# A change to a kernel

A Trainium2 kernel in raw Bass. Each change is traced through the code before it is run; then its result is given, and at the end why.

## The inputs

From the reference program:

~~~python
kernel_name = 'mk_seq_postln_d2_jaxref_r8_5086c0'
~~~

The reference program's inputs, by name, type and shape:

~~~text
L0_attn_x: float32 [16, 256, 128]
L0_attn_log_A: float32 [128, 32]
L0_attn_B_w: float32 [32, 128]
L0_attn_B_b: float32 [32]
L0_attn_C_w: float32 [32, 128]
L0_attn_C_b: float32 [32]
L0_attn_D_skip: float32 [128]
L0_attn_dt_w: float32 [128, 128]
L0_attn_dt_b: float32 [128]
L0_ffn_w_freq_real: float32 [128, 128]
L0_ffn_w_freq_imag: float32 [128, 128]
L0_ffn_bias: float32 [128]
L1_attn_xk: float32 [4, 128, 128]
L1_attn_xv: float32 [4, 128, 128]
L1_attn_time_decay: float32 [128, 1]
L1_attn_time_first: float32 [128, 1]
L1_attn_time_mix_k: float32 [1, 1, 128]
L1_attn_time_mix_v: float32 [1, 1, 128]
L1_attn_time_mix_r: float32 [1, 1, 128]
L1_attn_Wk: float32 [128, 128]
L1_attn_Wv: float32 [128, 128]
L1_attn_Wr: float32 [128, 128]
L1_attn_Wo: float32 [128, 128]
L1_ffn_w_gate: float32 [352, 128]
L1_ffn_w_up: float32 [352, 128]
L1_ffn_w_down: float32 [128, 352]
~~~

## The kernel

This version passes the check below. Parts that the changes do not touch are left out, as marked.

~~~python
from contextlib import ExitStack
import numpy as np
import concourse.bass as bass
from concourse import mybir
F32 = mybir.dt.float32
BF16 = mybir.dt.bfloat16
I32 = mybir.dt.int32
ALU = mybir.AluOpType
ACT = mybir.ActivationFunctionType
AX = mybir.AxisListType
P = 128
BATCH, SEQ = 16, 256
ROWS = BATCH * SEQ
CH = 512
NCH = ROWS // CH
SPC = CH // SEQ
TPC = CH // P
NST = 32
DL = P // NST
NG = P // DL
QD = 4
FF = 352
FT = 88
NFT = FF // FT
FCH = [(0, 128), (128, 128), (256, 96)]
QB = 16
PAD = SEQ + 1
CREDIT = 2
LN_EPS = 1e-5
K_CLAMP, K_EPS = 60.0, 1e-8
EXP_MASK = 0x7F800000
HALF_DOWN = 1.0 - 2.0 ** -24
MAGIC = 1.5 * 2.0 ** 22
(V_DTB, V_BB, V_CB, V_D1, V_DECAY, V_FIRST, V_MK, V_MV, V_MR, V_LOGA) = range(10)
NV = 9 + NG
(W_DT, W_FR, W_FI, W_COS, W_SIN, W_NSIN, W_COSN, W_NSINN, W_ID, W_K, W_V, W_R, W_O) = range(13)
NW = 13
WQN = 2 * NFT * P + FF
NB = 4
NH = 8
HB = 4
NU = 3
G_NORM2, G_NORM1 = 12, 14
LAG = 6
VP_A, VP_W, VP_Z = 5, 23, 33
def ready(c):
    return c + (1 + CREDIT)
def free(c):
    return c + (CREDIT - 1)
def build(nc, xT, vecs, mats, bcw, bias, wq_in, sel_in, red_in, out):
    with ExitStack() as ctx:
        def sb(name, shape, dt=F32):
            return ctx.enter_context(nc.sbuf_tensor(name, shape, dt))
        def sem(name):
            return ctx.enter_context(nc.semaphore(name))
# ... lines 56 to 62 left out
        mat = sb("mat", [P, NW, P])
# ... lines 64 to 73 left out
        wq = sb("wq", [P, WQN])[:, :]
        late = sb("late", [P, 2 * FF + 3 * P])
        wgT, wuT = late[:, 0:FF], late[:, FF:2 * FF]
        wdT = late[:, 2 * FF:].rearrange("p (j d) -> p j d", d=P)
# ... lines 78 to 85 left out
        ARENA = 26 * CH
        arena = sb("arena", [P, ARENA])
        top = [0]
        def work(n):
            a = arena[:, top[0]:top[0] + n]
            top[0] += n
            assert top[0] <= ARENA, top[0]
            return a
# ... lines 94 to 100 left out
        parts = [[part3[i // 3][k][:, i % 3, :] for k in range(2)] for i in range(6)]
# ... lines 102 to 104 left out
        top[0] = 0
        av = [work(CH) for _ in range(NB)]
        ub = [work(CH) for _ in range(NB)]
        hh = [work(CH) for _ in range(NH)]
        pp = [work(CH) for _ in range(NH)]
        sT = work(CH)
        xr2 = work(CH)
        top[0] = 0
        kc = [work(SPC * PAD) for _ in range(2)]
        kv = [work(SPC * PAD) for _ in range(2)]
        kve = [work(CH) for _ in range(2)]
        vc = [work(CH) for _ in range(2)]
        skv = work(SPC * PAD); sk = work(SPC * PAD)
        wkv = work(CH); wk = work(CH); rec = work(CH)
        th = [work(CH) for _ in range(2)]
        o1 = work(CH)
        oT = work(CH)
        top[0] = 0
        x3 = [work(CH) for _ in range(2)]
        xn = work(CH); xp = work(CH); xs = work(CH); xq = work(CH)
        xam = work(CH // QB); xsc = work(CH // QB); xri = work(CH // QB)
        xqT = [work(CH) for _ in range(2)]
        hth = [work(FF) for _ in range(HB)]
        hv = [work(FF) for _ in range(HB)]
        hn = [work(FF) for _ in range(HB)]
        hp = [work(FF) for _ in range(HB)]
        hs = [work(FF) for _ in range(HB)]
        ham = [work(FF // QB) for _ in range(HB)]
        hsc = [work(FF // QB) for _ in range(HB)]
        hri = [work(FF // QB) for _ in range(HB)]
        hqT = [work(3 * P) for _ in range(2)]
        UBANK = (2, 3, 4)
        WBANK = (4, 5, 7)
        bank = [ctx.enter_context(nc.psum_tensor(f"bank{i}", [P, CH], F32)) for i in range(8)]
        s_vec = sem("vec_loaded"); s_mat = sem("mats_loaded"); s_x = sem("x_loaded")
        s_wq = sem("ffn_weights_loaded"); s_sel = sem("selectors_loaded")
        s_out = sem("out_stored")
        s_vprep = sem("vector_prep")
        s_aprep = sem("scalar_prep")
        s_gprep = sem("gpsimd_prep")
        s_pprep = sem("tensor_prep")
        a_mm = sem("a_products")
        a_abs = sem("a_softplus")
        a_ln = sem("a_log")
        a_bc = sem("a_bc_out")
        a_rl = sem("a_relu")
        a_dt = sem("a_dt")
        a_u = sem("a_u")
        a_hi = sem("a_split_scalar")
        a_rd = sem("a_rest_dt")
        a_ru = sem("a_rest_u")
        a_mv = [sem(f"a_parts_moved{k}") for k in range(2)]
        a_sp = sem("a_parts_spread")
        b_dt = sem("b_dt_spread"); b_u = sem("b_u_spread")
        b_a = sem("b_decay"); b_ub = sem("b_drive")
        b_h = sem("b_state"); b_p = sem("b_read"); b_red = sem("b_reduced")
        b_yT = sem("b_y_out"); b_tr = sem("b_rows_ready"); b_rows = sem("b_rows_out")
        chunk_sems = {}
        def csem(name):
            chunk_sems[name] = sem(name)
            return chunk_sems[name]
        n_st = [sem(f"norm{i}_partial") for i in range(4)]
        n_mv = [csem(f"norm{i}_moments") for i in range(4)]
        n_ve = [csem(f"norm{i}_var_eps") for i in range(4)]
        n_rs = [csem(f"norm{i}_rstd") for i in range(4)]
        n_x = [csem(f"norm{i}_applied") for i in range(4)]
        f_tr = csem("x1_transposed"); f_ev = csem("x1_transposed_out"); f_mm = csem("fourier_product")
# ... lines 172 to 181 left out
        def az(c):
            return rows[:, bass.ds(c * TPC, TPC), :]
        def az_flat(c):
            return az(c).rearrange("p t d -> p (t d)")
        block = ctx.enter_context(nc.Block())
        spill = nc.dram_tensor("part_spill", (P, 2, 3, ROWS), BF16, kind="Internal").ap()
        @block.sync
        def _(sp):
# ... lines 190 to 192 left out
            sp.dma_start(bcm[:, :, :], bcw).then_inc(s_mat, 16)
            sp.dma_start(mat[:, :, :], mats).then_inc(s_mat, 16)
            sp.dma_start(xt[:, :], xT).then_inc(s_x, 16)
            sp.dma_start(wq, wq_in).then_inc(s_wq, 16)
            sp.dma_start(rows[0:96, 0:8, :], sel_in).then_inc(s_sel, 16)
            sp.dma_start(red[:, :], red_in).then_inc(s_sel, 16)
# ... lines 199 to 224 left out
        def _(pool):
# ... lines 226 to 232 left out
            def split_u(c, k):
                x = xt[:, bass.ds(c * CH, CH)]
                pool.wait_ge(a_dt, ready(c))
                pool.nop(nofuse=True)
                nc.gpsimd.tensor_tensor(uu[k], dtt[k], x, ALU.mult).then_inc(a_u, 1)
                pool.wait_ge(a_hi, 4 * c + 2)
                pool.wait_ge(a_u, c + 1)
                nc.gpsimd.tensor_tensor(ru[k], uu[k], parts[3][k], ALU.subtract).then_inc(a_ru, 1)
                pool.wait_ge(a_hi, 4 * c + 4)
                pool.wait_ge(a_ru, 2 * c + 1 + 2 * CREDIT)
                nc.gpsimd.tensor_tensor(parts[5][k], ru[k], parts[4][k], ALU.subtract).then_inc(a_ru, 1)
            pool.wait_ge(s_x, 16)
            with pool.Fori(0, NCH - 1, 2) as c:
                for k in range(2):
                    pool.wait_ge(a_mv[k], c * 16 + 16)
# ... lines 248 to 251 left out
            def read(c, g):
                pool.wait_ge(b_h, c * NG + (g + 1 + NH))
                pool.wait_ge(b_red, c * NG + (g + 1))
                pool.nop(nofuse=True)
                nc.gpsimd.tensor_tensor(pp[g % NH], hh[g % NH], crep[:, bass.ds(c * CH, CH)],
                                        ALU.mult).then_inc(b_p, 1)
            def rsqrt(i, c):
                pool.wait_ge(n_ve[i], ready(c))
                nc.gpsimd.tensor_tensor(rstd[:, i, :], ves[:, i, :], nhalf[:, :], ALU.pow).then_inc(n_rs[i], 1)
            def chunk(c, before=True, before2=True):
                for g in range(NG):
                    read(c, g)
                    if g == G_NORM2 + 1 and before2:
                        rsqrt(1, c - 2)
                    if g == G_NORM1 + 1 and before:
                        rsqrt(0, c - 1)
            chunk(0, False, False)
            chunk(1, True, False)
            with pool.Fori(2, NCH) as c:
                chunk(c)
            rsqrt(1, NCH - 2)
            rsqrt(0, NCH - 1)
            rsqrt(1, NCH - 1)
            def seqs(a):
                return a.rearrange("p (s t) -> p s t", s=SPC)
            def key_value(c, k):
                pool.wait_ge(r_kc, ready(c))
                pool.wait_ge(r_vc, ready(c))
                pool.wait_ge(r_skv, free(c))
                pool.wait_ge(r_kve, free(c))
                nc.gpsimd.tensor_tensor(seqs(kv[k])[:, :, 1:PAD], seqs(vc[k]), seqs(kc[k])[:, :, 1:PAD],
                                        ALU.mult).then_inc(r_kv, 1)
            def rwkv(c, k, last=False):
                pool.wait_ge(r_kve, ready(c))
                pool.wait_ge(r_skv, ready(c))
                pool.wait_ge(r_o1, c + CREDIT)
                nc.gpsimd.tensor_tensor(seqs(wkv), seqs(kve[k]), seqs(skv)[:, :, 0:SEQ], ALU.add).then_inc(r_wkv, 1)
                if not last:
                    key_value(c + 1, 1 - k)
                pool.wait_ge(r_rc, ready(c))
                pool.wait_ge(r_o1, ready(c))
                pool.wait_ge(r_mm, c + CREDIT)
                nc.gpsimd.tensor_tensor(oT, o1, rec, ALU.mult).then_inc(r_oT, 1)
            key_value(0, 0)
            rwkv(0, 0)
            with pool.Fori(1, NCH - 2, 2) as c:
                for k in range(2):
                    rsqrt(2, c + k - 1)
                    rwkv(c + k, 1 - k)
            rsqrt(2, NCH - 2)
            rwkv(NCH - 1, 1, last=True)
            rsqrt(2, NCH - 1)
            def blocks(a):
                return a.rearrange("p (b e) -> p b e", e=QB)
            def spread(s):
                return s.unsqueeze(2).to_broadcast([P, s.shape[1], QB])
            def norm_x(c, k):
                pool.wait_ge(x_am, ready(c))
                pool.wait_ge(x_s, c + CREDIT)
                nc.gpsimd.tensor_tensor(blocks(xn), blocks(x3[k]), spread(xri), ALU.mult).then_inc(x_n, 1)
            def quant_x(c):
                pool.wait_ge(x_s, ready(c))
                nc.gpsimd.tensor_tensor(xs, xs, xp, ALU.subtract).then_inc(x_qs, 1)
                pool.wait_ge(x_qs, ready(c))
                pool.wait_ge(x_tr, c + CREDIT)
                nc.gpsimd.tensor_tensor(blocks(xq), blocks(xs), spread(xsc), ALU.mult).then_inc(x_q, 1)
            def norm_h(c, t):
                pool.wait_ge(h_am, c * (3 * TPC) + (3 * t + 3))
                pool.wait_ge(h_s, c * TPC + (t + 1))
                nc.gpsimd.tensor_tensor(blocks(hn[t]), blocks(hv[t]), spread(hri[t]),
                                        ALU.mult).then_inc(h_n, 1)
            def quant_h(c, t):
                pool.wait_ge(h_s, c * TPC + (t + 1 + HB))
                nc.gpsimd.tensor_tensor(hs[t], hs[t], hp[t], ALU.subtract).then_inc(h_qs, 1)
                pool.wait_ge(h_qs, c * TPC + (t + 1))
                nc.gpsimd.tensor_tensor(blocks(hs[t]), blocks(hs[t]), spread(hsc[t]),
                                        ALU.mult).then_inc(h_q, 1)
# ... lines 329 to 351 left out
        def _(act):
            act.wait_ge(s_vec, 16)
            nc.scalar.activation(cst[:, 2:3], vec[:, V_DECAY:V_DECAY + 1], ACT.Exp).then_inc(s_aprep, 1)
            nc.scalar.activation(cst[:, 3:4], vec[:, V_FIRST:V_FIRST + 1], ACT.Exp).then_inc(s_aprep, 1)
            nc.scalar.activation(asc[:, :], vec[:, V_LOGA:V_LOGA + NG], ACT.Exp).then_inc(s_aprep, 1)
            act.wait_ge(s_aprep, 1)
            nc.scalar.activation(cst[:, 4:5], cst[:, 2:3], ACT.Exp, scale=-1.0).then_inc(s_aprep, 1)
            for s in (b_a, b_yT, f_ev, g_ev, g_row, r_vc, r_kc, r_kve, r_th, x_ld, x_ev):
                act.sem_inc(s, CREDIT)
            act.sem_inc(a_bc, 4)
            act.sem_inc(h_ev, 4)
            act.wait_ge(s_pprep, 1)
            nc.scalar.activation(pq[:, :, :], bank[6][:, 0:2 * P].rearrange("p (a b) -> p a b", b=P),
                                 ACT.Copy).then_inc(s_aprep, 1)
            act.wait_ge(s_pprep, 2)
            nc.scalar.activation(mfft[:, :], bank[7][:, 0:P], ACT.Copy).then_inc(s_aprep, 1)
            def bc_out(c, k):
                cols = bass.ds(c * CH, CH)
                act.wait_ge(a_mm, c * 3 + 3)
                nc.scalar.activation(brep[:, cols], bank[2 + k][:, :], ACT.Identity,
                                     bias=vec[:, V_BB:V_BB + 1]).then_inc(a_bc, 1)
                nc.scalar.activation(crep[:, cols], bank[4 + k][:, :], ACT.Identity,
                                     bias=vec[:, V_CB:V_CB + 1]).then_inc(a_bc, 1)
            def softplus(c, k):
                act.wait_ge(a_mm, c * 3 + 1)
                if k == 0:
                    act.wait_ge(s_gprep, 2)
                act.nop(nofuse=True)
                nc.scalar.activation(az(c), bank[k][:, :], ACT.Abs, bias=vec[:, V_DTB:V_DTB + 1]).then_inc(a_abs, 1)
                act.wait_ge(a_abs, 2 * c + 1)
                act.nop(nofuse=True)
                nc.scalar.activation(az(c), az(c), ACT.Exp, scale=-1.0).then_inc(a_abs, 1)
            def split(c, k):
                act.wait_ge(a_dt, ready(c))
                nc.scalar.activation(parts[0][k], dtt[k], ACT.Copy).then_inc(a_hi, 1)
                act.wait_ge(a_u, c + 1)
                nc.scalar.activation(parts[3][k], uu[k], ACT.Copy).then_inc(a_hi, 1)
                act.wait_ge(a_rd, 2 * c + 1)
                nc.scalar.activation(parts[1][k], rdt[k], ACT.Copy).then_inc(a_hi, 1)
                act.wait_ge(a_ru, 2 * c + 1 + 2 * CREDIT)
                nc.scalar.activation(parts[4][k], ru[k], ACT.Copy).then_inc(a_hi, 1)
            with act.Fori(0, NCH - 1, 2) as c:
                for k in range(2):
# ... lines 395 to 402 left out
            with act.Fori(0, NCH - 1, 2) as c:
                for k in range(2):
                    act.wait_ge(a_mv[k], c * 16 + 16)
                    split(c + k, k)
            act.wait_ge(s_vprep, VP_W)
            for k in range(2):
                act.wait_ge(a_mv[k], NCH * 16 + 16)
            def decay(c, g):
                act.wait_ge(b_dt, c * NG + (g + 1))
                act.wait_ge(b_h, c * NG + (g + 1 + NH - NB))
                nc.scalar.activation(
                    av[g % NB].rearrange("p (s t) -> p s t", s=SPC)[:, :, 1:SEQ],
                    bank[g % 2][:, :].rearrange("p (s t) -> p s t", s=SPC)[:, :, 1:SEQ],
                    ACT.Exp, scale=asc[:, g:g + 1]).then_inc(b_a, 1)
            def y_out(c):
                act.wait_ge(b_red, c * NG + (NG + NH))
                act.wait_ge(b_tr, c + CREDIT)
                nc.scalar.activation(sT, bank[5][:, :], ACT.Copy).then_inc(b_yT, 1)
            def x1_out(c):
                act.wait_ge(f_tr, ready(c))
                act.wait_ge(f_mm, c + CREDIT)
                nc.scalar.activation(xT1, bank[6][:, :], ACT.Copy).then_inc(f_ev, 1)
            def x2_rows(c):
                act.wait_ge(n_x[1], ready(c))
                act.nop(nofuse=True)
                nc.scalar.activation(rows[:, bass.ds(c * TPC, TPC), :],
                                     xr2.rearrange("p (t d) -> p t d", d=P), ACT.Copy).then_inc(g_row, 1)
            def x2_out(c):
                act.wait_ge(g_tr, ready(c))
                act.nop(nofuse=True)
                nc.scalar.activation(xt[:, bass.ds(c * CH, CH)], bank[7][:, :], ACT.Copy).then_inc(g_ev, 1)
            def scan_chunk(c, before=True, before2=True):
                for g in range(NG):
                    decay(c, g)
                    if g == 1 and before2:
                        x1_out(c - 2)
                    if g == 4 and before:
                        y_out(c - 1)
                    if g == 28 and before2:
                        x2_rows(c - 2)
                    if g == 31 and before2:
                        x2_out(c - 2)
            scan_chunk(0, False, False)
            scan_chunk(1, True, False)
            with act.Fori(2, NCH) as c:
                scan_chunk(c)
            x1_out(NCH - 2)
            y_out(NCH - 1)
            x2_rows(NCH - 2)
            x2_out(NCH - 2)
            x1_out(NCH - 1)
            x2_rows(NCH - 1)
            x2_out(NCH - 1)
            act.wait_ge(s_pprep, 3)
            nc.scalar.activation(wgT, bank[WBANK[0]][:, 0:FF], ACT.Copy).then_inc(s_aprep, 1)
            nc.scalar.activation(wuT, bank[WBANK[1]][:, 0:FF], ACT.Copy, scale=0.5).then_inc(s_aprep, 1)
            for j, (_, n) in enumerate(FCH):
                nc.scalar.activation(wdT[0:n, j, :], bank[WBANK[2]][0:n, j * P:(j + 1) * P],
                                     ACT.Copy).then_inc(s_aprep, 1)
            def seqs(a):
                return a.rearrange("p (s t) -> p s t", s=SPC)
            def keys(c, k):
                act.wait_ge(r_min, ready(c))
                nc.scalar.activation(seqs(kc[k])[:, :, 1:PAD], seqs(kc[k])[:, :, 1:PAD],
                                     ACT.Exp).then_inc(r_kc, 1)
                act.wait_ge(r_vr, ready(c))
                act.wait_ge(r_kv, free(c))
                nc.scalar.activation(vc[k], bank[1 + 3 * k][:, :], ACT.Copy).then_inc(r_vc, 1)
                act.wait_ge(r_o1, free(c))
                nc.scalar.activation(th[k], bank[2 + 3 * k][:, :], ACT.Tanh, scale=0.5).then_inc(r_th, 1)
                act.wait_ge(r_kv, ready(c))
                act.wait_ge(r_wkv, free(c))
                nc.scalar.activation(seqs(kve[k]), seqs(kv[k])[:, :, 1:PAD], ACT.Copy,
                                     scale=cst[:, 3:4]).then_inc(r_kve, 1)
            act.wait_ge(n_rs[1], ready(NCH - 1))
            with act.Fori(0, NCH - 1, 2) as c:
                for k in range(2):
                    keys(c + k, k)
            def x_evac(c, k):
                act.wait_ge(x_tr, ready(c))
                if not isinstance(c, int) or c > 1:
                    act.wait_ge(h_gu, c * TPC - TPC)
                nc.scalar.activation(xqT[k], bank[0][:, :], ACT.Copy).then_inc(x_ev, 1)
            def load_x(c, k):
                act.wait_ge(n_x[2], ready(c))
                act.wait_ge(x_n, free(c))
                act.nop(nofuse=True)
                nc.scalar.activation(x3[k].rearrange("p (t d) -> p t d", d=P), rows[:, bass.ds(c * TPC, TPC), :],
                                     ACT.Copy).then_inc(x_ld, 1)
            def tanh_g(c, t):
                act.wait_ge(h_gu, c * TPC + (t + 1))
                act.wait_ge(h_t, c * TPC + (t + 1))
                nc.scalar.activation(hth[t], bank[1 + t % 2][:, 0:FF], ACT.Tanh, scale=0.5).then_inc(h_th, 1)
            def h_evac(c, t):
                act.wait_ge(h_tr, c * TPC + (t + 1 + HB))
                act.wait_ge(h_dn, c * TPC + (t + 1))
                nc.scalar.activation(hqT[t % 2][:, 0:2 * P], bank[5][:, 0:2 * P], ACT.Copy).then_inc(h_ev, 1)
                nc.scalar.activation(hqT[t % 2][0:96, 2 * P:3 * P], bank[5][0:96, 2 * P:3 * P],
                                     ACT.Copy).then_inc(h_ev, 1)
            def ffn(c, k, cur=True, prev=True, following=True):
                for t in range(TPC):
# ... lines 504 to 526 left out
        def _(dve):
# ... lines 528 to 534 left out
            def step(ins):
                prep[0] += 1
                ins.then_inc(s_vprep, 1)
            nc.vector.memset(onesr[:, :], 1.0).then_inc(s_vprep, 1)
            prep[0] = 1
            dve.wait_ge(s_vec, 16)
            dve.wait_ge(s_aprep, 4)
            step(nc.vector.tensor_scalar(asc[:, :], asc[:, :], -1.0, None, ALU.mult))
            step(nc.vector.tensor_scalar(cst[:, 8:11], vec[:, V_MK:V_MR + 1], -1.0, 1.0, ALU.mult, ALU.add))
            step(nc.vector.tensor_scalar(cst[:, 11:12], vec[:, V_D1:V_D1 + 1], 1.0, None, ALU.add))
            dve.wait_ge(s_vprep, prep[0])
            dve.wait_ge(s_mat, 32)
            step(nc.vector.tensor_scalar(diag[:, :], mat[:, W_ID, :], cst[:, 11:12], None, ALU.mult))
# ... lines 548 to 554 left out
            step(nc.vector.memset(qz[:, :, :], 0.0))
            dve.wait_ge(s_vprep, prep[0])
            step(nc.vector.tensor_scalar(qz[:, :, 1:PAD], qz[:, :, 1:PAD], cst[:, 4:5], None, ALU.add))
            def relu(c):
                return relu_all[:, bass.ds(c * CH, CH)]
            def positive(c, k):
                dve.wait_ge(a_abs, 2 * c + 1)
                nc.vector.tensor_scalar(relu(c), bank[k][:, :], vec[:, V_DTB:V_DTB + 1], 0.0,
                                        ALU.add, ALU.max).then_inc(a_rl, 1)
            def softplus(c, k):
                dve.wait_ge(a_ru, 2 * c + 2)
                dve.wait_ge(a_ln, c + 1)
                dve.wait_ge(a_rl, ready(c))
                nc.vector.tensor_tensor(dtt[k], relu(c), az_flat(c), ALU.add).then_inc(a_dt, 1)
            def split(c, k):
                dve.wait_ge(a_hi, 4 * c + 1)
                dve.wait_ge(a_dt, ready(c))
                nc.vector.tensor_tensor(rdt[k], dtt[k], parts[0][k], ALU.subtract).then_inc(a_rd, 1)
                dve.wait_ge(a_hi, 4 * c + 3)
                dve.wait_ge(a_rd, 2 * c + 1)
                nc.vector.tensor_tensor(parts[2][k], rdt[k], parts[1][k], ALU.subtract).then_inc(a_rd, 1)
            with dve.Fori(0, NCH - 1, 2) as c:
                for k in range(2):
# ... lines 578 to 583 left out
            def blocks(a):
                return a.rearrange("p (b e) -> p b e", e=QB)
            def spread(s):
                return s.unsqueeze(2).to_broadcast([P, s.shape[1], QB])
            dve.wait_ge(s_wq, 16)
            def after(ins):
                step(ins)
                dve.wait_ge(s_vprep, prep[0])
            after(nc.vector.tensor_reduce(wam, blocks(wq), AX.X, ALU.max, apply_absolute_value=True))
            after(nc.vector.tensor_scalar(wsc, wam, 1.0 / 6.0, 1e-12, ALU.mult, ALU.max))
# ... lines 594 to 604 left out
            for i in range(NB):
                step(nc.vector.memset(av[i].rearrange("p (s t) -> p s t", s=SPC)[:, :, 0:1], 0.0))
            dve.wait_ge(s_vprep, prep[0])
            def drive(c, g):
                dve.wait_ge(b_u, c * NG + (g + 1))
                nc.vector.tensor_tensor(ub[g % NB], bank[UBANK[g % NU]][:, :], brep[:, bass.ds(c * CH, CH)],
                                        ALU.mult).then_inc(b_ub, 1)
            def scan(c, g):
                dve.wait_ge(b_ub, c * NG + (g + 1 + NB))
                dve.wait_ge(b_a, c * NG + (g + 1 + 2))
                dve.wait_ge(b_p, c * NG + (g + 1))
                nc.vector.tensor_tensor_scan(hh[g % NH], av[g % NB], ub[g % NB], 0.0,
                                             ALU.mult, ALU.add).then_inc(b_h, 1)
            def tile(a, t):
                return a[:, t * P:(t + 1) * P]
            def row(c, t):
                return rows[:, bass.ds(c * TPC + t, 1), :].rearrange("p a d -> p (a d)")
            def moments(i, c, src):
                for t in range(TPC):
                    nc.vector.bn_stats(st6[:, t, :], tile(src, t)).then_inc(n_st[i], 1)
                dve.wait_ge(n_st[i], c * TPC + TPC)
                dve.nop(nofuse=True)
                for t in range(TPC):
                    ins = nc.vector.bn_aggr(mvs[:, i, t, :], st6[:, t, :])
                ins.then_inc(n_mv[i], 1)
                dve.wait_ge(n_mv[i], ready(c))
                nc.vector.tensor_scalar(ves[:, i, :], mvs[:, i, :, 1], LN_EPS, None, ALU.add).then_inc(n_ve[i], 1)
            def apply(i, c, src, dst):
                dve.wait_ge(n_rs[i], ready(c))
                dve.nop(nofuse=True)
                for t in range(TPC):
                    ins = nc.vector.tensor_scalar(dst(t), tile(src, t), mvs[:, i, t, 0:1], rstd[:, i, t:t + 1],
                                                  ALU.subtract, ALU.mult)
                ins.then_inc(n_x[i], 1)
            def moments1(c):
                dve.wait_ge(b_tr, ready(c))
                dve.nop(nofuse=True)
                moments(0, c, bank[6])
            def moments2(c):
                dve.wait_ge(f_mm, ready(c))
                dve.nop(nofuse=True)
                moments(1, c, bank[7])
            def apply1(c):
                dve.wait_ge(f_tr, c + CREDIT)
                apply(0, c, bank[6], lambda t: tile(xr1, t))
            def apply2(c):
                dve.wait_ge(g_tr, c + CREDIT)
                dve.wait_ge(g_row, c + CREDIT)
                apply(1, c, bank[7], lambda t: tile(xr2, t))
            def chunk(c, before=True, before2=True):
                drive(c, 0)
                for g in range(NG):
                    if g + 1 < NG:
                        drive(c, g + 1)
                    scan(c, g)
                    if g == G_NORM2 and before2:
                        moments2(c - 2)
                    if g == G_NORM1 and before:
                        moments1(c - 1)
                    if g == G_NORM2 + 9 and before2:
                        apply2(c - 2)
                    if g == G_NORM1 + 10 and before:
                        apply1(c - 1)
            chunk(0, False, False)
            chunk(1, True, False)
            with dve.Fori(2, NCH) as c:
                chunk(c)
            moments2(NCH - 2)
            moments1(NCH - 1)
            apply2(NCH - 2)
            apply1(NCH - 1)
            moments2(NCH - 1)
            apply2(NCH - 1)
            def seqs(a):
                return a.rearrange("p (s t) -> p s t", s=SPC)
            for a in (*kc, *kv):
                step(nc.vector.memset(seqs(a)[:, :, 0:1], 0.0))
            dve.wait_ge(s_vprep, prep[0])
            decay_row = qz[:, :, :].rearrange("p s t -> p (s t)")
            def clamp(c, k):
                dve.wait_ge(r_k, ready(c))
                dve.wait_ge(r_kv, free(c))
                nc.vector.tensor_scalar(seqs(kc[k])[:, :, 1:PAD], seqs(bank[3 * k][:, :]), K_CLAMP, None,
                                        ALU.min).then_inc(r_min, 1)
            def rwkv(c, k, first=False, last=False):
                dve.wait_ge(r_kc, ready(c))
                nc.vector.tensor_tensor_scan(sk, decay_row, kc[k], 0.0, ALU.mult, ALU.add).then_inc(r_sk, 1)
                dve.wait_ge(r_kv, ready(c))
                dve.wait_ge(r_wkv, c + CREDIT)
                nc.vector.tensor_tensor_scan(skv, decay_row, kv[k], 0.0, ALU.mult, ALU.add).then_inc(r_skv, 1)
                dve.wait_ge(r_sk, ready(c))
                nc.vector.scalar_tensor_tensor(seqs(wk), seqs(kc[k])[:, :, 1:PAD], cst[:, 3:4],
                                               seqs(sk)[:, :, 0:SEQ], ALU.mult, ALU.add).then_inc(r_wk, 1)
                if not last:
                    clamp(c + 1, 1 - k)
                dve.wait_ge(r_wk, ready(c))
                nc.vector.tensor_scalar(wk, wk, K_EPS, None, ALU.add).then_inc(r_wke, 1)
                if not first:
                    dve.wait_ge(r_mm, c + CREDIT)
                    dve.nop(nofuse=True)
                    moments(2, c - 1, bank[7 - k])
                dve.wait_ge(r_wke, ready(c))
                dve.wait_ge(r_oT, c + CREDIT)
                nc.vector.reciprocal(rec, wk).then_inc(r_rc, 1)
                dve.wait_ge(r_wkv, ready(c))
                dve.wait_ge(r_th, ready(c))
                nc.vector.scalar_tensor_tensor(o1, th[k], 1.0, wkv, ALU.add, ALU.mult).then_inc(r_o1, 1)
                if not first:
                    apply(2, c - 1, bank[7 - k], lambda t: row(c - 1, t))
            clamp(0, 0)
            rwkv(0, 0, first=True)
            with dve.Fori(1, NCH - 2, 2) as c:
                rwkv(c, 1)
                rwkv(c + 1, 0)
            rwkv(NCH - 1, 1, last=True)
            dve.wait_ge(r_mm, ready(NCH - 1))
            moments(2, NCH - 1, bank[7])
            apply(2, NCH - 1, bank[7], lambda t: row(NCH - 1, t))
            def max_x(c, k):
                dve.wait_ge(x_ld, ready(c))
                dve.wait_ge(x_q, c + CREDIT)
                nc.vector.tensor_reduce(xam, blocks(x3[k]), AX.X, ALU.max, apply_absolute_value=True).then_inc(x_c, 1)
                dve.wait_ge(x_c, 2 * c + 1)
                nc.vector.tensor_scalar(xsc, xam, 1.0 / 6.0, 1e-12, ALU.mult, ALU.max).then_inc(x_c, 1)
                dve.wait_ge(x_c, 2 * c + 2)
                nc.vector.reciprocal(xri, xsc).then_inc(x_am, 1)
            def round_x(c):
                dve.wait_ge(x_n, ready(c))
                nc.vector.tensor_single_scalar(xp.bitcast(I32), xn.bitcast(I32), EXP_MASK,
                                               ALU.bitwise_and).then_inc(x_r, 1)
                dve.wait_ge(x_r, 2 * c + 1)
                nc.vector.tensor_scalar(xp, xp, 1.0, MAGIC, ALU.max, ALU.mult).then_inc(x_r, 1)
                dve.wait_ge(x_r, 2 * c + 2)
                nc.vector.scalar_tensor_tensor(xs, xn, HALF_DOWN, xp, ALU.mult, ALU.add).then_inc(x_s, 1)
            def gate_and_round(gate, rounded):
                if gate:
                    c, t = gate
                    dve.wait_ge(h_th, c * TPC + (t + 1))
                    dve.wait_ge(h_q, c * TPC + (t + 1))
                    nc.vector.scalar_tensor_tensor(hv[t], hth[t], 1.0, bank[1 + t % 2][:, 0:FF], ALU.add,
                                                   ALU.mult).then_inc(h_t, 1)
                if rounded:
# ... lines 747 to 750 left out
                if gate:
                    dve.wait_ge(h_t, c * TPC + (t + 1 + HB))
                    nc.vector.tensor_tensor(hv[t], hv[t], bank[3 + t % 2][:, 0:FF], ALU.mult).then_inc(h_v, 1)
                if rounded:
                    dve.wait_ge(h_c, cr * (2 * TPC) + (2 * r + 1))
# ... lines 756 to 793 left out
        def _(pe):
# ... lines 795 to 799 left out
            def mm(o, lhsT, rhs, start=True, stop=True, **kw):
                return nc.tensor.matmul(o, lhsT, rhs, start=start, stop=stop, **kw)
# ... lines 802 to 805 left out
            mm(bank[6][:, P:2 * P], mat[:, W_FI, :], mat[:, W_COS, :], True, False)
            mm(bank[6][:, P:2 * P], mat[:, W_FR, :], mat[:, W_NSIN, :], False, True).then_inc(s_pprep, 1)
            pe.wait_ge(s_aprep, 5)
            mm(bank[7][:, 0:P], pq[:, 0, :], mat[:, W_COSN, :], True, False)
            mm(bank[7][:, 0:P], pq[:, 1, :], mat[:, W_NSINN, :], False, False)
            mm(bank[7][:, 0:P], ident, ident, False, True).then_inc(s_pprep, 1)
            pe.wait_ge(s_x, 16)
            with pe.Fori(0, NCH - 1, 2) as c:
                for k in range(2):
                    x = xt[:, bass.ds((c + k) * CH, CH)]
                    pe.wait_ge(a_rl, c + (k + 1))
                    pe.wait_ge(a_bc, (c + k) * 2 + 2)
                    mm(bank[k][:, :], mat[:, W_DT, :], x).then_inc(a_mm, 1)
                    mm(bank[2 + k][:, :], bcm[:, 0, :], x).then_inc(a_mm, 1)
                    mm(bank[4 + k][:, :], bcm[:, 1, :], x).then_inc(a_mm, 1)
# ... lines 821 to 824 left out
            pe.wait_ge(a_bc, 2 * NCH + 4)
            pe.wait_ge(s_vprep, VP_A)
            pe.wait_ge(s_gprep, 2)
            def spread_group(c, g):
                gl, q = divmod(g, QD)
                cols = bass.ds(c * CH, CH)
                pe.wait_ge(b_a, c * NG + (g + 1))
                mm(bank[g % 2][:, :], sel[:, gl, :], dt3[:, q, cols]).then_inc(b_dt, 1)
                pe.wait_ge(b_ub, c * NG + (g + (3 if g < 2 else 2)))
                mm(bank[UBANK[g % NU]][:, :], sel[:, gl, :], u3[:, q, cols]).then_inc(b_u, 1)
            def reduce_group(c, g):
                gl, q = divmod(g, QD)
                if g == 0:
                    pe.wait_ge(b_yT, c + CREDIT)
                    mm(bank[5][:, :], diag[:, :], xt[:, bass.ds(c * CH, CH)], True, False,
                       skip_group_check=True)
                pe.wait_ge(b_p, c * NG + (g + 1 + NH))
                r = red[:, 28 - 4 * gl:60 - 4 * gl]
                ins = mm(bank[5][32 * q:32 * q + 32, :], r, pp[g % NH], False, gl == 7,
                         skip_group_check=True)
                ins.then_inc(b_red, 1)
            def transpose4(o, src):
                for t in range(TPC):
                    ins = nc.tensor.transpose(o[:, t * P:(t + 1) * P], src[:, t * P:(t + 1) * P], ident)
                return ins
            def to_rows(c):
                pe.wait_ge(b_yT, ready(c))
                pe.wait_ge(f_ev, c + CREDIT)
                transpose4(bank[6], sT).then_inc(b_tr, 1)
            def x1_transpose(c):
                pe.wait_ge(n_x[0], ready(c))
                transpose4(bank[6], xr1).then_inc(f_tr, 1)
            def fourier(c):
                pe.wait_ge(f_ev, ready(c))
                pe.wait_ge(g_ev, c + CREDIT)
                for t in range(TPC):
                    o = bank[7][:, t * P:(t + 1) * P]
                    mm(o, onesr[:, :], biasr[:, :], True, False)
                    ins = mm(o, xT1[:, t * P:(t + 1) * P], mfft[:, :], False, True)
                ins.then_inc(f_mm, 1)
            def x2_transpose(c):
                pe.wait_ge(n_x[1], ready(c))
                transpose4(bank[7], xr2).then_inc(g_tr, 1)
            def chunk(c, before=True, before2=True, last=False):
                for g in range(NG):
                    if g + LAG < NG:
                        spread_group(c, g + LAG)
                    elif not last:
                        spread_group(c + 1, g + LAG - NG)
                    reduce_group(c, g)
                    if g == 2 and before2:
                        fourier(c - 2)
                    if g == 4 and before:
                        to_rows(c - 1)
                    if g == G_NORM2 + 10 and before2:
                        x2_transpose(c - 2)
                    if g == G_NORM1 + 11 and before:
                        x1_transpose(c - 1)
            for g in range(LAG):
                spread_group(0, g)
            chunk(0, False, False)
            chunk(1, True, False)
            with pe.Fori(2, NCH - 1) as c:
                chunk(c)
            chunk(NCH - 1, last=True)
            fourier(NCH - 2)
            to_rows(NCH - 1)
            x2_transpose(NCH - 2)
            x1_transpose(NCH - 1)
            fourier(NCH - 1)
            x2_transpose(NCH - 1)
            pe.wait_ge(s_vprep, VP_W)
            pe.wait_ge(g_ev, ready(NCH - 1))
            for i in range(2):
                for j in range(NFT):
                    nc.tensor.transpose(bank[WBANK[i]][:, j * FT:(j + 1) * FT],
                                        wq[0:FT, (i * NFT + j) * P:(i * NFT + j + 1) * P], mat[0:FT, W_ID, 0:FT])
            for j, (f, n) in enumerate(FCH):
                ins = nc.tensor.transpose(bank[WBANK[2]][0:n, j * P:(j + 1) * P],
                                          wq[:, 2 * NFT * P + f:2 * NFT * P + f + n], ident)
            ins.then_inc(s_pprep, 1)
            def seqs(a):
                return a.rearrange("p (s t) -> p s t", s=SPC)
            def products(c, k):
                x = xt[:, bass.ds(c * CH, CH)]
                pe.wait_ge(g_ev, ready(c))
                for i in range(3):
                    if i == 0:
                        pe.wait_ge(r_min, free(c))
                    elif i == 1:
                        pe.wait_ge(r_vc, free(c))
                    else:
                        pe.wait_ge(r_th, free(c))
                    mm(bank[3 * k + i][:, :], wmix[:, 2 * i, :], x, True, False, skip_group_check=True)
                    ins = mm(seqs(bank[3 * k + i][:, :])[:, :, 1:SEQ], wmix[:, 2 * i + 1, :],
                             seqs(x)[:, :, 0:SEQ - 1], False, True, skip_group_check=True)
                    if i == 0:
                        ins.then_inc(r_k, 1)
                ins.then_inc(r_vr, 1)
            def row(c, t):
                return rows[:, bass.ds(c * TPC + t, 1), :].rearrange("p a d -> p (a d)")
            def output(c, k):
                pe.wait_ge(g_row, ready(c))
                pe.wait_ge(n_x[2], free(c))
                for t in range(TPC):
                    o = bank[6 + k][:, t * P:(t + 1) * P]
                    mm(o, ident, row(c, t), True, False)
                    if t == 0:
                        pe.wait_ge(r_oT, ready(c))
                    ins = mm(o, oT[:, t * P:(t + 1) * P], mat[:, W_O, :], False, True)
                ins.then_inc(r_mm, 1)
            pe.wait_ge(s_aprep, 11)
            products(0, 0)
            with pe.Fori(0, NCH - 2, 2) as c:
                for k in range(2):
                    products(c + k + 1, 1 - k)
                    output(c + k, k)
            products(NCH - 1, 1)
            output(NCH - 2, 0)
            output(NCH - 1, 1)
            pe.wait_ge(r_vc, ready(NCH - 1))
            pe.wait_ge(r_th, ready(NCH - 1))
            pe.wait_ge(n_x[2], ready(NCH - 1))
            def transpose3(c):
                pe.wait_ge(x_q, ready(c))
                pe.wait_ge(x_ev, c + CREDIT)
                for t in range(TPC):
                    ins = nc.tensor.transpose(bank[0][:, t * P:(t + 1) * P], xq[:, t * P:(t + 1) * P], ident)
                ins.then_inc(x_tr, 1)
            def gate_up(c, k, t):
                b = t % 2
                if t == 0:
                    pe.wait_ge(x_ev, ready(c))
                pe.wait_ge(h_v, c * TPC + (t - 1 + HB))
                xqt = xqT[k][:, t * P:(t + 1) * P]
                mm(bank[1 + b][:, 0:FF], xqt, wgT)
                mm(bank[3 + b][:, 0:FF], xqt, wuT).then_inc(h_gu, 1)
            def transpose_h(c, t):
                pe.wait_ge(h_q, c * TPC + (t + 1 + HB))
                pe.wait_ge(h_ev, c * (2 * TPC) + (2 * t + 4))
                for j, (f, n) in enumerate(FCH):
                    ins = nc.tensor.transpose(bank[5][0:n, j * P:(j + 1) * P], hs[t][:, f:f + n], ident)
                ins.then_inc(h_tr, 1)
            def down(c, k, t):
                if t == 0:
                    pe.wait_ge(n_x[3], free(c))
                o = bank[6 + k][:, t * P:(t + 1) * P]
                mm(o, ident, row(c, t), True, False)
                pe.wait_ge(h_ev, c * (2 * TPC) + (2 * t + 2 + 4))
                for j, (f, n) in enumerate(FCH):
                    ins = mm(o, hqT[t % 2][0:n, j * P:(j + 1) * P], wdT[0:n, j, :], False, j == len(FCH) - 1)
                ins.then_inc(h_dn, 1)
# ... lines 977 to 1000 left out
def program(nc, ins, out):
    build(nc, ins["xT"], ins["vecs"], ins["mats"], ins["bcw"], ins["bias"], ins["wq"], ins["sel"], ins["red"],
          out.rearrange("s (h p) d -> p (s h) d", p=P))
def constants():
    i = np.arange(P)
    ang = 2.0 * np.pi * ((i[:, None] * i[None, :]) % P) / P
    cos, sin = np.cos(ang), np.sin(ang)
    tables = [t.astype(np.float32) for t in (cos, sin, -sin, cos / P, -sin / P, np.eye(P))]
    sel = np.zeros((3, NST, NG // QD, DL, NST), np.float32)
    red = np.zeros((DL, NST, 60), np.float32)
    for dl in range(DL):
        red[dl, :, 28 + dl] = 1.0
        for gl in range(NG // QD):
            sel[:, DL * gl + dl, gl, dl, :] = 1.0
    return tables, sel.reshape(3 * NST, NG // QD, P), red.reshape(P, 60)
def layout(v):
    tables, sel, red = constants()
    col = lambda a: np.asarray(a).reshape(-1, 1)
    rep = lambda a: np.tile(np.asarray(a).reshape(-1, 1), (DL, 1))
# ... lines 1020 to 1027 left out
    bcw = np.stack([np.tile(t("L0_attn_B_w"), (1, DL)), np.tile(t("L0_attn_C_w"), (1, DL))], axis=1)
    wq = np.zeros((P, WQN), np.float32)
# ... lines 1030 to 1035 left out
def kernel(**inputs):
# ... lines 1037 to 1039 left out
    arrays, ins = {}, {}
    for name, a in layout(inputs).items():
        a = np.ascontiguousarray(a)
        arrays[f"in_{name}"] = a
        ins[name] = nc.dram_tensor(f"in_{name}", a.shape, mybir.dt.from_np(a.dtype), kind="ExternalInput").ap()
    out = nc.dram_tensor("out_rows", (BATCH, SEQ, P), F32, kind="ExternalOutput").ap()
# ... lines 1046 to 1049 left out
~~~

## The check

Each version is built for the chip and then run in the instruction-level simulator with its race detector on. The run must end, and the outputs must be finite and agree with the reference within bounds. A version can fail by a data race, a semaphore race, a deadlock, NaN or inf, wrong values, a read of memory that it has not written, or a refusal by the build. The simulator fills memory that was never written with NaN and refuses most reads of bytes that still belong to an earlier tile.

## Change 1, to the kernel above

~~~diff
--- before.py
+++ after.py
@@ -134,7 +134,6 @@
         hri = [work(FF // QB) for _ in range(HB)]
         hqT = [work(3 * P) for _ in range(2)]
         UBANK = (2, 3, 4)
-        WBANK = (4, 5, 7)
         bank = [ctx.enter_context(nc.psum_tensor(f"bank{i}", [P, CH], F32)) for i in range(8)]
         s_vec = sem("vec_loaded"); s_mat = sem("mats_loaded"); s_x = sem("x_loaded")
         s_wq = sem("ffn_weights_loaded"); s_sel = sem("selectors_loaded")
@@ -271,7 +270,6 @@
                 chunk(c)
             rsqrt(1, NCH - 2)
             rsqrt(0, NCH - 1)
-            rsqrt(1, NCH - 1)
             def seqs(a):
                 return a.rearrange("p (s t) -> p s t", s=SPC)
             def key_value(c, k):
@@ -294,6 +292,7 @@
                 nc.gpsimd.tensor_tensor(oT, o1, rec, ALU.mult).then_inc(r_oT, 1)
             key_value(0, 0)
             rwkv(0, 0)
+            rsqrt(1, NCH - 1)
             with pool.Fori(1, NCH - 2, 2) as c:
                 for k in range(2):
                     rsqrt(2, c + k - 1)
@@ -448,17 +447,6 @@
                 scan_chunk(c)
             x1_out(NCH - 2)
             y_out(NCH - 1)
-            x2_rows(NCH - 2)
-            x2_out(NCH - 2)
-            x1_out(NCH - 1)
-            x2_rows(NCH - 1)
-            x2_out(NCH - 1)
-            act.wait_ge(s_pprep, 3)
-            nc.scalar.activation(wgT, bank[WBANK[0]][:, 0:FF], ACT.Copy).then_inc(s_aprep, 1)
-            nc.scalar.activation(wuT, bank[WBANK[1]][:, 0:FF], ACT.Copy, scale=0.5).then_inc(s_aprep, 1)
-            for j, (_, n) in enumerate(FCH):
-                nc.scalar.activation(wdT[0:n, j, :], bank[WBANK[2]][0:n, j * P:(j + 1) * P],
-                                     ACT.Copy).then_inc(s_aprep, 1)
             def seqs(a):
                 return a.rearrange("p (s t) -> p s t", s=SPC)
             def keys(c, k):
@@ -474,8 +462,22 @@
                 act.wait_ge(r_wkv, free(c))
                 nc.scalar.activation(seqs(kve[k]), seqs(kv[k])[:, :, 1:PAD], ACT.Copy,
                                      scale=cst[:, 3:4]).then_inc(r_kve, 1)
-            act.wait_ge(n_rs[1], ready(NCH - 1))
-            with act.Fori(0, NCH - 1, 2) as c:
+            keys(0, 0)
+            x2_rows(NCH - 2)
+            x2_out(NCH - 2)
+            x1_out(NCH - 1)
+            keys(1, 1)
+            act.wait_ge(s_pprep, 3)
+            nc.scalar.activation(wgT, bank[6][:, 0:FF], ACT.Copy).then_inc(s_aprep, 1)
+            x2_rows(NCH - 1)
+            x2_out(NCH - 1)
+            act.wait_ge(s_pprep, 4)
+            nc.scalar.activation(wuT, bank[7][:, 0:FF], ACT.Copy, scale=0.5).then_inc(s_aprep, 1)
+            act.wait_ge(s_pprep, 5)
+            for j, (_, n) in enumerate(FCH):
+                nc.scalar.activation(wdT[0:n, j, :], bank[6][0:n, j * P:(j + 1) * P],
+                                     ACT.Copy).then_inc(s_aprep, 1)
+            with act.Fori(2, NCH - 1, 2) as c:
                 for k in range(2):
                     keys(c + k, k)
             def x_evac(c, k):
@@ -669,14 +671,12 @@
             chunk(1, True, False)
             with dve.Fori(2, NCH) as c:
                 chunk(c)
+            def seqs(a):
+                return a.rearrange("p (s t) -> p s t", s=SPC)
             moments2(NCH - 2)
             moments1(NCH - 1)
-            apply2(NCH - 2)
-            apply1(NCH - 1)
-            moments2(NCH - 1)
-            apply2(NCH - 1)
-            def seqs(a):
-                return a.rearrange("p (s t) -> p s t", s=SPC)
+            dve.wait_ge(b_p, NCH * NG + NH)
+            dve.wait_ge(b_red, NCH * NG + NH)
             for a in (*kc, *kv):
                 step(nc.vector.memset(seqs(a)[:, :, 0:1], 0.0))
             dve.wait_ge(s_vprep, prep[0])
@@ -712,7 +712,11 @@
                 if not first:
                     apply(2, c - 1, bank[7 - k], lambda t: row(c - 1, t))
             clamp(0, 0)
+            apply2(NCH - 2)
+            apply1(NCH - 1)
             rwkv(0, 0, first=True)
+            moments2(NCH - 1)
+            apply2(NCH - 1)
             with dve.Fori(1, NCH - 2, 2) as c:
                 rwkv(c, 1)
                 rwkv(c + 1, 0)
@@ -887,22 +891,6 @@
             with pe.Fori(2, NCH - 1) as c:
                 chunk(c)
             chunk(NCH - 1, last=True)
-            fourier(NCH - 2)
-            to_rows(NCH - 1)
-            x2_transpose(NCH - 2)
-            x1_transpose(NCH - 1)
-            fourier(NCH - 1)
-            x2_transpose(NCH - 1)
-            pe.wait_ge(s_vprep, VP_W)
-            pe.wait_ge(g_ev, ready(NCH - 1))
-            for i in range(2):
-                for j in range(NFT):
-                    nc.tensor.transpose(bank[WBANK[i]][:, j * FT:(j + 1) * FT],
-                                        wq[0:FT, (i * NFT + j) * P:(i * NFT + j + 1) * P], mat[0:FT, W_ID, 0:FT])
-            for j, (f, n) in enumerate(FCH):
-                ins = nc.tensor.transpose(bank[WBANK[2]][0:n, j * P:(j + 1) * P],
-                                          wq[:, 2 * NFT * P + f:2 * NFT * P + f + n], ident)
-            ins.then_inc(s_pprep, 1)
             def seqs(a):
                 return a.rearrange("p (s t) -> p s t", s=SPC)
             def products(c, k):
@@ -933,13 +921,33 @@
                         pe.wait_ge(r_oT, ready(c))
                     ins = mm(o, oT[:, t * P:(t + 1) * P], mat[:, W_O, :], False, True)
                 ins.then_inc(r_mm, 1)
+            def weights(o, parts):
+                for at, n, src, m in parts:
+                    ins = nc.tensor.transpose(o[0:n, at:at + m], src, mat[0:m, W_ID, 0:m])
+                ins.then_inc(s_pprep, 1)
+            pe.wait_ge(b_a, NCH * NG + CREDIT)
+            pe.wait_ge(b_ub, NCH * NG + NB)
+            pe.wait_ge(s_vprep, VP_W)
+            products(0, 0)
+            fourier(NCH - 2)
+            to_rows(NCH - 1)
+            products(1, 1)
+            x2_transpose(NCH - 2)
+            x1_transpose(NCH - 1)
+            fourier(NCH - 1)
+            pe.wait_ge(f_ev, ready(NCH - 1))
+            weights(bank[6], [(j * FT, P, wq[0:FT, j * P:(j + 1) * P], FT) for j in range(NFT)])
+            x2_transpose(NCH - 1)
+            pe.wait_ge(g_ev, ready(NCH - 1))
+            weights(bank[7], [(j * FT, P, wq[0:FT, (NFT + j) * P:(NFT + j + 1) * P], FT) for j in range(NFT)])
+            pe.wait_ge(s_aprep, 7)
+            weights(bank[6], [(j * P, n, wq[:, 2 * NFT * P + f:2 * NFT * P + f + n], P)
+                              for j, (f, n) in enumerate(FCH)])
             pe.wait_ge(s_aprep, 11)
-            products(0, 0)
-            with pe.Fori(0, NCH - 2, 2) as c:
+            with pe.Fori(0, NCH - 3, 2) as c:
                 for k in range(2):
-                    products(c + k + 1, 1 - k)
+                    products(c + k + 2, k)
                     output(c + k, k)
-            products(NCH - 1, 1)
             output(NCH - 2, 0)
             output(NCH - 1, 1)
             pe.wait_ge(r_vc, ready(NCH - 1))
~~~

### Trace

1. The hunks, in order.
 - `WBANK` goes. PSUM banks 4 and 5 no longer stage the FFN weights.
 - Pool: `rsqrt(1, NCH - 1)` moves from before `key_value(0, 0)` to after `rwkv(0, 0)`.
 - ACT: the tail (`x2_rows`, `x2_out`, `x1_out`, weight evacuations) is interleaved with `keys(0, 0)` and `keys(1, 1)`. Weights now come from banks 6, 7, 6 at `s_pprep` 3, 4, 5. The wait on `n_rs[1]` goes, and the loop starts at 2.
 - DVE: waits on `b_p` and `b_red` are added, the memsets and `clamp(0, 0)` come forward, and `apply2(6)`, `apply1(7)`, `moments2(7)`, `apply2(7)` surround `rwkv(0, 0)`.
 - PE: the old tail goes. `products(0, 0)` and `products(1, 1)` are interleaved with it, `weights` is added, and the loop runs products two ahead.

2. Arena overlap. With CH = 512 and SPC*PAD = 514, the scan phase has av 0–2048, ub 2048–4096, hh 4096–8192, pp 8192–12288, sT to 12800 and xr2 to 13312. The next phase has kc and kv 0–2056, kve to 3080, vc to 4104, skv and sk to 5132, wkv, wk, rec to 6668, th to 7692, o1 to 8204 and oT to 8716. So sT and xr2, still live in the tail, are not covered. av, ub, hh, pp[0] and pp[1] are.

3. Does removing `act.wait_ge(n_rs[1], ready(NCH - 1))` let ACT overwrite live hh? Its first write needs `act.wait_ge(r_min, ready(c))`, and `clamp(0, 0)` follows `dve.wait_ge(b_p, NCH * NG + NH)` and the same for `b_red`. The scan's wait `c * NG + (g + 1)` with eight hh slots implies a credit of 8 on `b_p`. `y_out`'s `NG + NH` implies 8 on `b_red`. So 264 means all 256 reads and all 256 reductions are complete. A finished read implies a finished scan, so av and ub are free too. Pool writes kv only after `r_kc`, and oT only after `r_rc`, both downstream of the DVE wait. DVE's o1, touching pp[0], follows it directly. Closed.

4. Are banks 0–2 free at `products(0, 0)`? Banks 0 and 1 are read by `decay`, which increments `b_a`. ACT credits 2, so 258 = `NCH * NG + CREDIT` is every decay. Bank 2 is read by `drive`. For g = 0 the previous user of bank 2 is group 30 of the chunk before, 31 increments in, and the spread waits `c*32 + 3`, so the credit is 4 = NB. Then 260 is every drive, and this covers banks 3 and 4 as well. `products(1, 1)` also writes bank 5, read by `y_out(7)`. `to_rows(7)`, earlier on PE, waits `b_yT` ready(7). No conflict.

5. Is wmix ready without `s_aprep` 11? Its writer is in left-out lines. `VP_W` is waited for before `products(0, 0)`. onesr, asc and two cst steps, then diag, make 5 = `VP_A`; the remaining preparation lies in lines 548–604. Nothing printed places wmix after 23, and the `s_aprep` increments 7–11 are only the late weights. That wait was not the one guarding wmix.

6. Banks 6 and 7 in the tail. `fourier(6)` needs `f_ev` 9 (`x1_out(6)`) and `g_ev` 8 (`x2_out(5)`, in chunk 7). `to_rows(7)` needs `f_ev` 9, so bank 6 has been read. `x1_transpose(7)` needs `n_x[0]` 10, after `apply1(7)` read bank 6. `fourier(7)` needs `f_ev` 10 and `g_ev` 9, after `x2_out(6)`. The first `weights(bank[6])` follows `f_ev` 10; `x2_transpose(7)` follows `n_x[1]` 10; `weights(bank[7])` follows `g_ev` 10. The second bank 6 use follows `s_aprep` 7. ACT's count: 4, pq 5, mfft 6, wgT 7, wuT 8, wdT 9–11. `output` starts after 11. Each write follows the previous reader.

7. `weights` operands: the first calls use `wq[0:88, 128 columns]` with identity 88x88 into `[128, 88]` at 0, 88, 176, 264, which fills the 352 columns read. The last uses m = 128 and n = 128, 128, 96. Shapes and partitions match the removed transposes.

8. Could the four queues block one another? ACT runs `x1_out(6)`, then `y_out(7)`; `b_tr` 9 comes from `to_rows(6)` in chunk 7. PE passes `products(0, 0)`, since `r_min` 1 and the others are credits, then `fourier(6)` and `to_rows(7)`. DVE passes `moments2(6)`, `moments1(7)` and `clamp(0, 0)`. Pool passes `rsqrt(1, 6)` and `rsqrt(0, 7)` and reaches `key_value(0, 0)`. ACT's `keys(0, 0)` then completes, its `r_kv` 3 coming from Pool.

9. The continuation. DVE `apply2(6)` needs `g_tr` 8 and `g_row` 8, both from chunk 7; `apply1(7)` needs `f_tr` 9 from chunk 7. In `rwkv(0, 0)`, `clamp(1, 1)` needs only `products(1, 1)`, whose waits are credits. Pool's `key_value(1)` needs ACT's `keys(1, 1)`, which stands behind `x2_out(6)` and `x1_out(7)`. PE supplies those transposes from `n_x[1]` 9 and `n_x[0]` 10, issued by DVE before `rwkv(0, 0)`. So `keys(1, 1)` runs, Pool writes oT(0), and only then needs `n_ve[1]` 10 for `rsqrt(1, 7)`. DVE reaches `moments2(7)` after o1(0), which needs wkv(0) and th(0), not `rsqrt(1, 7)`. No cycle.

10. The rest of the tail: ACT waits `s_pprep` 3, given by PE after `f_ev` 10; `x2_rows(7)` follows `apply2(7)`; `s_pprep` 4 and 5 follow. PE's `s_aprep` 11 arrives with no need of an output. DVE meanwhile waits in `rwkv(1)` at `clamp(2, 0)` for `products(2, 0)`, which PE issues next. Closed.

11. PE loop `Fori(0, 5, 2)`: c = 0, 2, 4 gives products 2–7 and outputs 0–5, then 6 and 7. ACT's loop gives keys 2–7. `products(4, 0)` waits `r_min` 5, which is clamp(2), `r_vc` 5 and `r_th` 5, which are keys(2). th(2) needs `r_o1` 3, o1(0). clamp(2) sits in `rwkv(1)` before its wait for `r_mm` 3, and output(0) precedes `products(4, 0)` anyway. The last trip, `products(7, 1)`, needs clamp(5) and keys(5), with output(4) already issued. The bank sets 3k alternate as the credits assume.

12. Shared DVE state: `st6` is rewritten only after the earlier `n_mv` wait. `mvs[:, 1]` is rewritten by `moments2(7)` after `f_mm` 10, which descends from `n_x[1]` 9, so `apply2(6)` has finished. `rstd[:, 1]` is rewritten by Pool after `n_ve[1]` 10, downstream of that. xr2 is rewritten after `g_tr` 9 and `g_row` 9. Engines stay ordered by semaphores throughout, as the Trainium skill's PSUM page asks of two engines sharing a bank and quadrant.

13. Weighing: no printed line shows a fault. The riskiest new access is ACT, DVE and Pool writing the reused arena while the scan tail is live; `dve.wait_ge(b_p, NCH * NG + NH)` with its `b_red` twin closes it. Left-out declarations of xr1 and xT1 keep a small doubt. The forecast is a pass.

Verdict before the run: it passes the check (chance of passing: 87 in 100).

### Result

The version passed the check.

## Why change 1 passed

A near version deadlocked:

~~~text
DeadlockException: Deadlock detected!
simulate(): machine quiescent with 27 timeline(s) still parked — deadlock:
  core 0 I-1779: parked on SemWait { wait: SyncWait { sync_type: semaphore, id: 150, ant_name: Some("norm1_applied"), wait_mode: sem_ge_imm, wait_value: Some(10), wait_reg: None }, receive_overhead_ns: 4 }
  core 0 I-231: parked on SemWait { wait: SyncWait { sync_type: semaphore, id: 152, ant_name: Some("norm3_applied"), wait_mode: sem_ge_reg, wait_value: None, wait_reg: Some("SP_tmp_228") }, receive_overhead_ns: 0 }
[cut]
~~~

From that version to this one:

~~~diff
--- before.py
+++ after.py
@@ -467,4 +467,5 @@
             x2_out(NCH - 2)
             x1_out(NCH - 1)
+            keys(1, 1)
             act.wait_ge(s_pprep, 3)
             nc.scalar.activation(wgT, bank[6][:, 0:FF], ACT.Copy).then_inc(s_aprep, 1)
@@ -477,5 +478,4 @@
                 nc.scalar.activation(wdT[0:n, j, :], bank[6][0:n, j * P:(j + 1) * P],
                                      ACT.Copy).then_inc(s_aprep, 1)
-            keys(1, 1)
             with act.Fori(2, NCH - 1, 2) as c:
                 for k in range(2):
~~~

The place that could most easily break is `rsqrt(1, NCH - 1)`, which change 1 puts behind Pool's `rwkv(0, 0)`. That body holds `key_value(1, 1)`, whose wait `r_kc` at `ready(1)` = 4 needs ACT's `keys(1, 1)`. Without that rsqrt, `n_rs[1]` cannot reach 10, so `apply2(NCH - 1)` cannot run and `n_x[1]` stays below 10. The deciding rule comes from the code: each engine meets its waits in queue order.

The passing line is `keys(1, 1)` directly after `x1_out(NCH - 1)`. It stands ahead of `x2_rows(NCH - 1)`, which waits `n_x[1]` at 10. Its own `r_min` comes from `clamp(1, 1)` in DVE's `rwkv(0, 0)`, before `moments2(NCH - 1)`, so no circle closes.

In the near version `keys(1, 1)` came after the `wdT` copies. ACT stood at `x2_rows(NCH - 1)`, DVE at `apply2(NCH - 1)`, Pool at `key_value(1, 1)`: a circle. The message shows I-1779 parked on `norm1_applied` at 10, likely ACT's `x2_rows(NCH - 1)` or PE's `x2_transpose(NCH - 1)`, which wait for the same value. The SP wait on `norm3_applied` is downstream.

On a chip. No chip run of this version is shown, and a pass in the simulator leaves that open.

The trace in hindsight. The forecast was right. Step 9 decided it: it traced `key_value(1)` to `keys(1, 1)` and found that ACT reaches it without `n_x[1]` 10.

Two side remarks are false. Step 8, "since r_min 1 and the others are credits": `products(0, 0)` also waits `g_ev` at 3, met by `x2_out(0)`. Step 9, "whose waits are credits": `products(1, 1)` also waits `g_ev` at 4, met by `x2_out(1)`. Both are met in the scan loop, so the conclusions stand.

The initial credits of `r_min` and `r_kv`, and the wmix writer in step 5, rest on left-out lines. The run settles those doubts and the xr1 and xT1 doubt for the simulator only.

To carry over. When tail work of one stage is interleaved with the first trips of the next across several queues, follow each moved wait through the queue position of its producer on every engine, looking for a circle such as `keys(1, 1)` behind `x2_rows(NCH - 1)`.
